# A change to a kernel

A Trainium2 kernel in raw Bass. Each change is traced through the code before it is run; then its result is given, and at the end why.

## The inputs

From the reference program:

~~~python
kernel_name = 'mk_decoder_postln_d2_seqx_r8_a5d8b7'
~~~

The reference program's inputs, by name, type and shape:

~~~text
x: float32 [8, 128, 512]
ctx_4096: float32 [8, 128, 512]
L0_attn_w1: float32 [512, 512]
L0_attn_w2: float32 [512, 512]
L0_attn_b2: float32 [512]
L0_attn_sparse_mask: float32 [512, 512]
L0_ffn_base_W: float32 [512, 512]
L0_ffn_router_W: float32 [8, 512]
L0_ffn_lora_A: float32 [8, 512, 16]
L0_ffn_lora_B: float32 [8, 16, 512]
L1_attn_in_proj_w: float32 [18560, 512]
L1_attn_conv_w: float32 [10240, 1, 4]
L1_attn_conv_b: float32 [10240]
L1_attn_dt_bias: float32 [128]
L1_attn_A_log: float32 [128]
L1_attn_D: float32 [128]
L1_attn_norm_w: float32 [8192]
L1_attn_out_proj_w: float32 [512, 8192]
L1_xattn_Wq: float32 [512, 4096]
L1_xattn_Wk: float32 [512, 1024]
L1_xattn_Wv: float32 [512, 1024]
L1_xattn_Wo: float32 [4096, 512]
L1_xattn_q_norm_w: float32 [128]
L1_xattn_k_norm_w: float32 [128]
L1_ffn_gate: float32 [8, 16]
L1_ffn_kernel: float32 [512, 512]
L1_ffn_bias: float32 [512]
L1_ffn_lora_A: float32 [16, 32, 512]
L1_ffn_lora_B: float32 [16, 512, 32]
L1_ffn_lora_A_shared: float32 [32, 512]
L1_ffn_lora_B_shared: float32 [512, 32]
~~~

## The kernel

This version passes the check below. Parts that the changes do not touch are left out, as marked.

~~~python
from contextlib import ExitStack
import concourse.bass as bass
from concourse import mybir
F32 = mybir.dt.float32
F32R = mybir.dt.float32r
ALU = mybir.AluOpType
ACT = mybir.ActivationFunctionType
AX = mybir.AxisListType
P = 128
NB = 8
S = 128
T = NB * S
D = 512
KD = D // P
HALF = T // 2
# ... lines 16 to 19 left out
HM, PM, NM, GM, KM = 128, 64, 128, 8, 4
INTER = HM * PM
JT = INTER // GM // P
HG = HM // GM
GATE0, HS0, B0T, C0T, DT0 = 0, 64, 128, 136, 144
NCONV = JT + 2
# ... lines 26 to 32 left out
START = 64
LAST = 6
class Core:
    def __init__(self, nc, ctx):
        self.nc, self.ctx, self.sems = nc, ctx, []
        sb = self.keep
# ... lines 39 to 41 left out
        self.ident = sb("ident", [P, P])
# ... lines 43 to 45 left out
        self.rstd = sb("rstd", [P, NB, 1])
        self.bank = [ctx.enter_context(nc.psum_tensor(f"bank{i}", [P, 512], F32)) for i in range(8)]
    def keep(self, name, shape, dt=F32):
        return self.ctx.enter_context(self.nc.sbuf_tensor(name, shape, dt))
    def sem(self, name):
        handle = self.nc.alloc_semaphore(name)
        self.sems.append(handle)
        return handle
# ... lines 54 to 60 left out
        self.sems = []
# ... lines 62 to 67 left out
        self.rstd = c.sem(tag + "_norm_rstd")
        self.normed = c.sem(tag + "_norm_normed")
        self.turned = c.sem(tag + "_norm_turned")
# ... lines 71 to 91 left out
        last = pe.transpose(bank[:, k * P:(k + 1) * P], c.X[:, b, k * P:(k + 1) * P], c.ident[:])
# ... lines 93 to 105 left out
def sems(c, prefix, names):
    return {n: c.sem(prefix + n) for n in names.split()}
def stage_masked_dense(c, x, w1, w2t, mask, b2, identity, nxt):
    nc = c.nc
    with ExitStack() as st:
        def sb(name, shape, dt=F32):
            return st.enter_context(nc.sbuf_tensor(name, shape, dt))
        W1 = sb("a_w1", [P, KD, D])
        W2 = sb("a_w2", [P, KD, D])
        MASK = sb("a_mask", [P, KD, D])
        B2 = sb("a_b2", [P, D])
        A = sb("a_attn", [P, KD, D])
        AH = sb("a_attn_hi", [P, KD, D], F32R)
        AL = sb("a_attn_lo", [P, KD, D], F32R)
# ... lines 120 to 253 left out
    def sb(name, shape, dt=F32):
        return st.enter_context(c.nc.sbuf_tensor(name, shape, dt))
    return dict(CTX=sb("b_ctx", [P, NB, D]), DFT=sb("b_dft", [P, 12 * P]), ctx=ctx, dft=dft)
def stage_autocorrelation(c, loaded, nxt):
    nc = c.nc
    with ExitStack() as st:
        def sb(name, shape, dt=F32):
            return st.enter_context(nc.sbuf_tensor(name, shape, dt))
# ... lines 262 to 268 left out
        NM, SUM, RS = sb("b_negmax", [P, 4]), sb("b_sum", [P, 4]), sb("b_rsum", [P, 4])
# ... lines 270 to 282 left out
        with nc.Block() as block:
# ... lines 284 to 386 left out
            def _(v):
# ... lines 388 to 436 left out
                for b in range(NB):
# ... lines 438 to 441 left out
                    if b:
                        v.wait_ge(q["out_ready"], b)
                    for i, (t, w) in enumerate(((AV, 5), (BV, 6), (BV, 5), (AV, 6))):
                        v.tensor_tensor(PR[:, i, :], t[:], c.bank[w][:, :], ALU.mult).then_inc(q["products"], 1)
# ... lines 446 to 449 left out
                    v.wait_ge(q["out_ready"], b + 1)
                    v.tensor_tensor(c.X[:, b, :], c.X[:, b, :], c.bank[7][:, :], ALU.add).then_inc(s.summed, 1)
# ... lines 452 to 457 left out
NR = E0 * R0 + E0
def routed_weights(c, st, base_t, router_lora_a, lora_b):
    def sb(name, shape, dt=F32):
        return st.enter_context(c.nc.sbuf_tensor(name, shape, dt))
    return dict(W=sb("c_w", [P, KD, D]), WH=sb("c_w_hi", [P, KD, D], F32R), WL=sb("c_w_lo", [P, KD, D], F32R),
                A=sb("c_a", [P, KD, NR]), AH=sb("c_a_hi", [P, KD, NR], F32R), AL=sb("c_a_lo", [P, KD, NR], F32R),
                B=sb("c_b", [P, D]), base_t=base_t, router_lora_a=router_lora_a, lora_b=lora_b)
def stage_routed_lora(c, w):
    nc = c.nc
    WH, WL, AH, AL, B = w["WH"], w["WL"], w["AH"], w["AL"], w["B"]
    with ExitStack() as st:
        def sb(name, shape, dt=F32):
            return st.enter_context(nc.sbuf_tensor(name, shape, dt))
        L, LR = sb("c_logits", [P, NB, 16]), sb("c_less2", [P, NB, 16])
        M, M2 = sb("c_max", [P, NB, 8]), sb("c_max2", [P, NB, 8])
        NM, SUM, RS = sb("c_negmax", [P, NB]), sb("c_sum", [P, NB]), sb("c_rsum", [P, NB])
        EX, WD = sb("c_exp", [P, NB, E0]), sb("c_wd", [P, NB, E0])
        MID, MT = sb("c_mid", [P, 2, P]), sb("c_mid_t", [P, 2, P])
        q = sems(c, "c_", "const low_ready logits max max2 negmax exp less2 picked rsum scaled mid "
                          "mt_ready mt_copied out_ready")
        s = NormSems(c, "c")
        with nc.Block() as block:
            @block.tensor
            def _(pe):
# ... lines 482 to 490 left out
                for b in range(NB):
# ... lines 492 to 497 left out
                    pe.transpose(c.bank[5][:, 0:P], MID[:, b % 2, :], c.ident[:]).then_inc(q["mt_ready"], 1)
# ... lines 499 to 504 left out
                    pe.matmul(c.bank[2 + b % 2][:, :], MT[:, b % 2, :], B[:], start=False,
                              stop=True).then_inc(q["out_ready"], 1)
# ... lines 507 to 510 left out
            def _(act):
                def exp(b):
                    act.wait_ge(q["negmax"], b + 1)
                    act.activation(EX[:, b, :], L[:, b, 0:E0], ACT.Exp, bias=NM[:, b:b + 1]).then_inc(q["exp"], 1)
                exp(0)
                for b in range(NB):
                    if b + 1 < NB:
                        exp(b + 1)
                    act.wait_ge(q["mt_ready"], b + 1)
                    if b >= 2:
                        act.wait_ge(q["out_ready"], b - 1)
                    act.activation(MT[:, b % 2, :], c.bank[5][:, 0:P], ACT.Copy).then_inc(q["mt_copied"], 1)
# ... lines 523 to 526 left out
            def _(pool):
                pool.memset(L[:], NEG).then_inc(q["const"], 1)
# ... lines 529 to 531 left out
            def _(v):
                def route(b):
# ... lines 534 to 539 left out
                    v.tensor_scalar(NM[:, b:b + 1], M[:, b, 0:1], -1.0, None, ALU.mult).then_inc(q["negmax"], 1)
# ... lines 541 to 545 left out
                    v.wait_ge(q["exp"], b + 1)
                    v.scalar_tensor_tensor(WD[:, b, :], LR[:, b, 0:E0], TAKEN, EX[:, b, :], ALU.is_le, ALU.mult,
# ... lines 548 to 551 left out
                    v.tensor_scalar(WD[:, b, :], WD[:, b, :], RS[:, b:b + 1], SCALING0, ALU.mult,
                                    ALU.mult).then_inc(q["scaled"], 1)
# ... lines 554 to 556 left out
                    v.tensor_tensor(MID[:, b % 2, :].rearrange("p (e r) -> p e r", e=E0),
                                    low[:, 0:E0 * R0].rearrange("p (e r) -> p e r", e=E0),
                                    WD[:, b, :].rearrange("p (e o) -> p e o", o=1).broadcast_to([P, E0, R0]),
                                    ALU.mult).then_inc(q["mid"], 1)
                v.wait_ge(q["const"], 1)
                route(0)
                for b in range(NB):
# ... lines 564 to 567 left out
                    v.wait_ge(q["out_ready"], b + 1)
                    v.tensor_tensor(c.X[:, b, :], c.X[:, b, :], c.bank[2 + b % 2][:, :], ALU.add).then_inc(s.summed, 1)
                    norm_moments(c, v, s, b)
                    if b >= 2:
                        turned_lo(c, v, s, b - 2, c.bank[4])
                norm_apply(c, v, s, NB - 1)
                turned_lo(c, v, s, NB - 2, c.bank[4])
                turned_lo(c, v, s, NB - 1, c.bank[4])
def stage_mixer_dt(c, m, w_dt, dt_bias, a_log, params, rows):
    nc = c.nc
    with ExitStack() as st:
        def sb(name, shape, dt=F32):
# ... lines 580 to 589 stand in the diff
                sp.dma_start(W[:], w_dt.rearrange("p (k n) -> p k n", k=KD)).then_inc(q["in_"], 16)
# ... lines 591 to 597 stand in the diff
            def _(pe):
                pe.wait_ge(q["w_lo"], 1)
                for h in range(2):
                    for k in range(KD):
                        t = slice(h * HALF, (h + 1) * HALF)
                        last = three_pass(pe, c.bank[h][:, :], WH[:, k, :], WL[:, k, :], c.XH[:, k, t],
# ... lines 604 to 621 stand in the diff
                act.activation(EX[:], N[:], ACT.Exp, scale=-1.0).then_inc(q["exp"], 1)
                act.wait_ge(q["one"], 1)
# ... lines 624 to 637 stand in the diff
                v.tensor_tensor(WL[:], W[:], WH[:].bitcast(F32), ALU.subtract).then_inc(q["w_lo"], 1)
                for h in range(2):
                    v.wait_ge(q["x_ready"], h + 1)
                    v.tensor_scalar(U[:, h * HALF:(h + 1) * HALF], c.bank[h][:, :], BIAS[:], None,
                                    ALU.add).then_inc(q["u"], 1)
                v.wait_ge(q["exp"], 1)
                v.tensor_scalar(N[:], EX[:], 1.0, None, ALU.add).then_inc(q["one"], 1)
                v.wait_ge(q["log"], 1)
                v.scalar_tensor_tensor(N[:], N[:], -1.0, EX[:], ALU.add, ALU.subtract).then_inc(q["rest"], 1)
                v.wait_ge(q["inverse"], 1)
                v.wait_ge(q["rest"], 1)
                v.tensor_tensor(Z[:], Z[:], N[:], ALU.mult).then_inc(q["ratio"], 1)
                v.wait_ge(q["ratio"], 1)
                v.tensor_tensor(LN[:], LN[:], Z[:], ALU.subtract).then_inc(q["ratio"], 1)
                v.wait_ge(q["ratio"], 2)
# ... lines 653 to 671 stand in the diff
        def sb(name, shape, dt=F32):
            return st.enter_context(nc.sbuf_tensor(name, shape, dt))
        WR = sb("d_w", [P, WSLOT, KD, P])
# ... lines 675 to 696 stand in the diff
            return i if i < 2 else 1 + i // 2
        def is_gate(i):
            return i >= 3 and i % 2 == 1
        def wait_w_used(eng, g, i):
            if i < 0:
                g, i = g - 1, i + LPG
            if is_gate(i):
                eng.wait_ge(q["gate_ready"], START + g * (2 * JT) + 2 * ((i - 3) // 2) + 2)
            else:
                eng.wait_ge(q["conv_ready"], START + g * (2 * NCONV) + 2 * conv_item(i) + 2)
        def proj_bank(i, h):
            return c.bank[(0, 6)[i % 2] + h]
        def tokens(h):
            return slice(h * HALF, (h + 1) * HALF)
        def heads(ap, b0, j):
            return ap[:, b0:b0 + 4, 2 * j:2 * j + 2].rearrange("p b (h o) -> p b h o", o=1)\
                .broadcast_to([P, 4, 2, PM])
        WO_AFTER = {2: (0, 1), 3: (2,), 4: (3,), 5: (4,), 6: (5,), 7: (6, 7)}
        with nc.Block() as block:
            @block.sync
            def _(sp):
                def weight(g, i):
                    sp.wait_ge(q["w_split"], START + g * LPG + i - WSLOT + 1)
                    sp.dma_start(WR[:, i % WSLOT, :, :], w_groups[bass.ds(g, 1), i, :, :]
                                 .rearrange("o p (k n) -> p (o k) n", k=KD)).then_inc(w_in[i % WSLOT], 16)
                def group(g):
                    weight(g, 0)
                    weight(g, 1)
                    for j in range(JT):
# ... lines 726 to 734 stand in the diff
                                         .rearrange("o p n -> p (o n)")).then_inc(wo_in[i % 2], 16)
                group(0)
                with sp.Fori(1, GM) as g:
                    group(g)
            @block.tensor
            def _(pe):
                def project(g, i):
                    pe.wait_ge(q["w_split"], START + g * LPG + i + 1)
                    w = i % WSLOT
                    if i == 5:
                        pe.wait_ge(q["acc"], START + g * NB)
                    for h in range(2):
                        p, pg = (i - 2, g) if i >= 2 else (LPG + i - 2, g - 1)
                        if is_gate(p):
                            pe.wait_ge(q["gate"], START + pg * (2 * JT) + (p - 3) + h + 1)
                        else:
                            pe.wait_ge(q["tap"], START + 3 * (pg * (2 * NCONV) + 2 * conv_item(p) + h + 1))
                        for k in range(KD):
                            last = three_pass(pe, proj_bank(i, h)[:, :], WH[:, w, k, :], WL[:, w, k, :],
                                              c.XH[:, k, tokens(h)], c.XL[:, k, tokens(h)],
                                              k == 0, k == KD - 1)
                        last.then_inc(q["gate_ready"] if is_gate(i) else q["conv_ready"], 1)
                def cb(g):
                    pe.wait_ge(q["silu"], START + g * (2 * NCONV) + 4)
                    pe.wait_ge(q["skip"], START + 2 * g * JT)
                    for h in range(2):
# ... lines 761 to 764 left out
                        last.then_inc(q["cb_ready"], 1)
                def turn_hs(g, j):
                    for h in range(2):
                        pe.wait_ge(q["silu"], START + g * (2 * NCONV) + 2 * (2 + j) + h + 1)
                        pe.wait_ge(q["xdt"], START + 2 * (g * JT + j - 1) + h + 1)
                        for b in range(4 * h, 4 * h + 4):
                            last = pe.transpose(c.bank[4 + h][:, (b % 4) * P:(b % 4 + 1) * P],
                                                HS[:, j % 2, b * S:(b + 1) * S], c.ident[:])
                        last.then_inc(q["hs_turned"], 1)
                def scan(g, j):
                    if j == 0:
                        pe.wait_ge(q["var"], START + g * NB)
                    for h in range(2):
                        pe.wait_ge(q["scores"], START + 2 * (g * JT + j) + h + 1)
                        pe.wait_ge(q["xdt"], START + 2 * (g * JT + j) + h + 1)
                        pe.wait_ge(q["skip"], START + 2 * (g * JT + j - 1) + h + 1)
                        for b in range(4 * h, 4 * h + 4):
# ... lines 782 to 788 stand in the diff
                    pe.wait_ge(q["gate"], START + (g + 1) * (2 * JT) + (0 if last_group else 2))
                    for b in range(NB):
                        pe.wait_ge(q["acc"], START + g * NB + b - 1)
                        for j in range(JT):
                            if j % 4 == 0:
                                pe.wait_ge(q["g_lo"], START + 2 * (g * NB + b) + j // 4 + 1)
                            x = (j // 4) % 2
                            last = three_pass(pe, c.bank[6 + b % 2][:, :], GH[:, x, j % 4, :], GL[:, x, j % 4, :],
                                              WOH[:, j, :], WOL[:, j, :], j == 0, j == JT - 1)
                            if j % 4 == 3:
                                last.then_inc(q["out_ready"], 1)
                        if b == 0:
                            pe.wait_ge(q["skip"], START + 2 * (g + 1) * JT)
                            if not last_group:
                                pe.wait_ge(q["cb"], START + 2 * (g + 2))
                        pe.wait_ge(q["sq_sum"], START + g * NB + b + 1)
                        pe.wait_ge(q["var"], START + g * NB + b)
                        pe.matmul(c.bank[2][:, 2 * b:2 * b + 2], SQS[:, b % 2, :], m["ONE2"][:], start=True,
                                  stop=True).then_inc(q["ssq_ready"], 1)
                        if last_group and b >= 3:
                            turn(c, pe, s, b - 3, c.bank[4])
                def group(g, last_group=False):
# ... lines 811 to 815 left out
                    if not last_group:
                        project(g + 1, 0)
                    scan(g, JT - 1)
                    if not last_group:
# ... lines 820 to 822 left out
                        cb(g + 1)
                        turn_hs(g + 1, 0)
                    out(g, last_group)
# ... lines 826 to 828 left out
                cb(0)
                project(0, 3)
                turn_hs(0, 0)
                with pe.Fori(0, GM - 1) as g:
                    group(g)
                group(GM - 1, True)
# ... lines 835 to 837 left out
            def _(act):
                def w_hi(g, i):
# ... lines 840 to 842 left out
                    act.activation(WH[:, i % WSLOT, :, :], WR[:, i % WSLOT, :, :], ACT.Copy).then_inc(q["w_hi"], 1)
                def wo_hi(g, i):
                    act.wait_ge(q["wo_scaled"], START + g * JT + i + 1)
                    act.wait_ge(q["out_ready"], START + 2 * g * NB)
                    act.activation(WOH[:, i, :], WOR[:, i % 2, :], ACT.Copy).then_inc(q["wo_hi"], 1)
                def evac(g, i):
                    n = conv_item(i)
                    for h in range(2):
                        act.wait_ge(q["conv_ready"], START + g * (2 * NCONV) + 2 * n + h + 1)
                        if n == 0 and h == 0:
                            act.wait_ge(q["conv_par"], START + g + 1)
                        if i < 2:
                            act.wait_ge(q["cb_ready"], START + 2 * g)
                            dst = BC[:, i, tokens(h)]
                        else:
                            j = n - 2
                            act.wait_ge(q["skip"], START + 2 * (g * JT + j - 1))
                            dst = HS[:, j % 2, tokens(h)]
                        act.activation(dst, proj_bank(i, h)[:, :], ACT.Identity, bias=PC[:, n, KM:KM + 1],
                                       scale=PC[:, n, KM - 1:KM]).then_inc(q["evac"], 1)
                def silu(g, i):
                    n = conv_item(i)
                    for h in range(2):
                        act.wait_ge(q["tap"], START + 3 * (g * (2 * NCONV) + 2 * n + h + 1))
                        dst = BC[:, i, tokens(h)] if i < 2 else HS[:, (n - 2) % 2, tokens(h)]
                        act.activation(dst, dst, ACT.Silu).then_inc(q["silu"], 1)
                def gate(g, j):
                    for h in range(2):
# ... lines 871 to 881 stand in the diff
                    for x in range(2):
                        act.wait_ge(q["out_ready"], START + 2 * (g * NB + b - 1) + x + 1)
                        act.activation(GH[:, x, :, :], GT[:, 4 * x:4 * x + 4, b * S:(b + 1) * S],
                                       ACT.Copy).then_inc(q["g_hi"], 1)
                def gated_sq(g, b):
                    act.wait_ge(q["sq_sum"], START + g * NB + b)
                    act.activation(SQ[:, :, :], GT[:, :, b * S:(b + 1) * S], ACT.Square).then_inc(q["g_sq"], 1)
                def group(g, last_group=False):
                    for j in range(JT - 1):
                        i = 4 + 2 * j
                        w_hi(g, i + 1)
                        evac(g, i)
                        if i + 2 < LPG:
                            w_hi(g, i + 2)
                        elif not last_group:
                            w_hi(g + 1, 0)
                        silu(g, i)
# ... lines 899 to 905 stand in the diff
                        w_hi(g + 1, 2)
                        evac(g + 1, 1)
                        w_hi(g + 1, 3)
                        evac(g + 1, 2)
                    gated_hi(g, 0)
                    if not last_group:
                        silu(g + 1, 0)
                        silu(g + 1, 1)
# ... lines 914 to 920 stand in the diff
                        gated_sq(g, b)
                        if last_group and b >= 4:
                            turned_hi(c, act, s, b - 4, c.bank[4])
                for i in range(3):
                    w_hi(0, i)
                evac(0, 0)
                w_hi(0, 3)
                silu(0, 0)
                evac(0, 1)
                w_hi(0, 4)
                silu(0, 1)
# ... lines 932 to 938 stand in the diff
                for b in range(NB - 4, NB):
                    turned_hi(c, act, s, b, c.bank[4])
            @block.gpsimd
            def _(pool):
                def w_lo(g, i):
                    w = i % WSLOT
                    pool.wait_ge(q["w_hi"], START + g * LPG + i + 1)
                    pool.tensor_tensor(WL[:, w, :, :], WR[:, w, :, :], WH[:, w, :, :].bitcast(F32),
                                       ALU.subtract).then_inc(q["w_split"], 1)
                def wo(g, i):
                    if i == 0:
                        pool.wait_ge(q["wo_split"], START + g * JT)
                        pool.tensor_copy(PN[:], m["PAR"][:, bass.ds(g, 1), NCONV * (KM + 1) + JT:]
                                         .rearrange("p o n -> p (o n)")).then_inc(q["nw"], 1)
                        pool.wait_ge(q["nw"], START + g + 1)
                    pool.wait_ge(wo_in[i % 2], 16 * (g * (JT // 2) + i // 2 + 1))
                    pool.tensor_tensor(WOR[:, i % 2, :], WOR[:, i % 2, :], PN[:, i:i + 1].broadcast_to([P, D]),
                                       ALU.mult).then_inc(q["wo_scaled"], 1)
# ... lines 957 to 970 stand in the diff
                        pool.tensor_tensor(GL[:, x, :, :], GT[:, 4 * x:4 * x + 4, b * S:(b + 1) * S],
                                           GH[:, x, :, :].bitcast(F32), ALU.subtract).then_inc(q["g_lo"], 1)
                def rstd(g, b):
                    pool.wait_ge(q["var"], START + g * NB + b + 1)
                    pool.tensor_tensor(RV[:, b:b + 1], VAR[:, b:b + 1], c.mhalf[:, 0:1], ALU.pow).then_inc(q["rstd"], 1)
                def group(g, last_group=False):
# ... lines 977 to 983 stand in the diff
                            w_lo(g + 1, 0)
                        for k in WO_AFTER.get(j + 1, ()):
                            wo(g, k)
# ... lines 987 to 993 stand in the diff
                        w_lo(g + 1, 4)
                    for b in range(1, NB + 1):
# ... lines 996 to 1007 stand in the diff
                norm_rstd(c, pool, s, NB - 1)
            @block.vector
            def _(v):
# ... lines 1011 to 1024 stand in the diff
                def conv(g, i):
                    n = conv_item(i)
                    for h in range(2):
                        item = g * (2 * NCONV) + 2 * n + h
                        dst = BC[:, i, tokens(h)] if i < 2 else HS[:, (n - 2) % 2, tokens(h)]
                        dst = dst.rearrange("p (b t) -> p b t", b=4)
                        src = proj_bank(i, h)[:, :].rearrange("p (b t) -> p b t", b=4)
                        v.wait_ge(q["evac"], START + item + 1)
                        for back in range(1, KM):
                            if back > 1:
                                v.wait_ge(q["tap"], START + 3 * item + back - 1)
                            v.scalar_tensor_tensor(dst[:, :, back:], src[:, :, :S - back],
# ... lines 1037 to 1053 stand in the diff
                        v.wait_ge(q["y_ready"], START + 2 * (g * JT + j - 1) + h + 1)
# ... lines 1055 to 1068 stand in the diff
                        v.wait_ge(q["g_lo"], START + 2 * g * NB)
                        v.wait_ge(q["g_sq"], START + g * NB)
                    for h in range(2):
                        n = 2 * (g * JT + j) + h
                        gt = GT[:, j, tokens(h)]
                        v.wait_ge(q["y_ready"], START + n + 1)
                        v.scalar_tensor_tensor(gt, HS[:, j % 2, tokens(h)], PD[:, j:j + 1], c.bank[2 + h][:, :],
                                               ALU.mult, ALU.add).then_inc(q["skip"], 1)
                        v.wait_ge(q["skip"], START + n + 1)
                        v.wait_ge(q["gate"], START + n + 1)
                        v.tensor_tensor(gt, gt, GATE[:, j % 2, tokens(h)], ALU.mult).then_inc(q["gated"], 1)
                def acc(g, last_group):
                    for b in range(NB + 1):
                        if b < NB:
                            v.wait_ge(q["g_sq"], START + g * NB + b + 1)
                            v.wait_ge(q["ssq_ready"], START + g * NB + b - 1)
                            v.tensor_reduce(SQS[:, b % 2, :], SQ[:].rearrange("p j t -> p t j"), AX.X, ALU.add)\
                             .then_inc(q["sq_sum"], 1)
                        if b:
                            v.wait_ge(q["rstd"], START + g * NB + b)
                            v.wait_ge(q["out_ready"], START + 2 * (g * NB + b))
                            v.scalar_tensor_tensor(c.X[:, b - 1, :], c.bank[6 + (b - 1) % 2][:, :], RV[:, b - 1:b],
                                                   c.X[:, b - 1, :], ALU.mult, ALU.add).then_inc(q["acc"], 1)
                        if b and last_group:
                            v.wait_ge(q["acc"], START + g * NB + b)
# ... lines 1094 to 1096 left out
                        if last_group and 4 <= b < NB:
                            turned_lo(c, v, s, b - 4, c.bank[4])
                        if b < NB:
                            v.wait_ge(q["ssq_ready"], START + g * NB + b + 1)
                            v.wait_ge(q["rstd"], START + g * NB + b)
                            v.tensor_scalar(VAR[:, b:b + 1], c.bank[2][:, 2 * b:2 * b + 1], 1.0 / (JT * P), 1e-5,
                                            ALU.mult, ALU.add).then_inc(q["var"], 1)
                        if last_group and b >= 2:
# ... lines 1105 to 1137 stand in the diff
                norm_apply(c, v, s, NB - 1)
                for b in range(NB - 4, NB):
# ... lines 1140 to 1154 stand in the diff
def stage_cross_attention(c, ctx_dram, w_heads, norm_w):
    nc = c.nc
    NI = 2 + 2 * GQ
    K_ITEM, V_ITEM, Q_ITEM, O_ITEM = 2, 3, (0, 1, 4, 5), 6
    NQ = 2 * GQ
    with ExitStack() as st:
        def sb(name, shape, dt=F32):
            return st.enter_context(nc.sbuf_tensor(name, shape, dt))
        CH, CL = sb("e_ctx_hi", [P, KD, T], F32R), sb("e_ctx_lo", [P, KD, T], F32R)
        KH, KL = sb("e_k_hi", [P, 2, KV], F32R), sb("e_k_lo", [P, 2, KV], F32R)
        VH, VL = sb("e_v_hi", [P, 4, 2, HD], F32R), sb("e_v_lo", [P, 4, 2, HD], F32R)
        QH, QL = sb("e_q_hi", [P, GQ, T], F32R), sb("e_q_lo", [P, GQ, T], F32R)
# ... lines 1167 to 1170 left out
        SQ = sb("e_q_sq", [P, 2, HALF])
# ... lines 1172 to 1176 left out
        NW = sb("e_norm_w", [P, 2])
        ONES = sb("e_ones", [P, 2])
        RQ = sb("e_rq", [P, GQ * NB])
        MX, NM, SUM, RS = (sb("e_" + n, [P, 2, GQ]) for n in "mx nm sum rs".split())
        w_in = [c.sem(f"e_w_in{i}") for i in range(2)]
        ctx_in = [c.sem(f"e_ctx_in{b}") for b in range(2)]
        const = c.sem("e_const")
        ct = sems(c, "e_ctx_", "turned hi lo")
        q = sems(c, "e_", "w_hi w_split kv_proj k_sq k_var k_rk k_norm k_turned k_hi k_lo v_hi v_lo q_proj q_sq "
                          "q_hi q_lo q_ssq q_var rq scored max negmax exp rsum probs pt_ready pt_hi pt_lo o_ready "
                          "o_hi o_lo out_ready acc")
# ... lines 1188 to 1197 left out
        def half(n):
            return slice((n % 2) * HALF, (n % 2 + 1) * HALF)
        with nc.Block() as block:
            @block.sync
            def _(sp):
                sp.dma_start(NW[:], norm_w).then_inc(const, 16)
                for b in range(NB):
                    if b >= 2:
                        sp.wait_ge(ct["turned"], b - 1)
                    sp.dma_start(CTX[:, b % 2, :], ctx_dram[b]).then_inc(ctx_in[b % 2], 16)
                def turn_(kh):
                    for i in range(NI):
                        sp.wait_ge(q["w_split"], START + kh * NI + i - 1)
                        sp.dma_start(WR[:, i % 2, :], w_heads[bass.ds(kh, 1), i, :, :]
# ... lines 1212 to 1215 left out
            def _(pe):
                for b in range(NB):
# ... lines 1218 to 1220 left out
                    for k in range(KD):
                        last = pe.transpose(c.bank[6 + b % 2][:, k * P:(k + 1) * P], CTX[:, b % 2, k * P:(k + 1) * P],
                                            c.ident[:])
                    last.then_inc(ct["turned"], 1)
# ... lines 1225 to 1237 left out
                def q_ssq(kh, n):
                    pe.wait_ge(q["q_sq"], START + kh * NQ + n + 1)
                    if n == 0:
                        pe.wait_ge(q["exp"], START + 4 * kh * NB)
                    elif n % 2 == 0:
                        pe.wait_ge(q["q_var"], START + kh * GQ + n // 2)
                    for i in range(4):
                        col = 2 * ((n // 2) * NB + (n % 2) * 4 + i)
                        last = pe.matmul(c.bank[2][:, col:col + 2], SQ[:, n % 2, i * P:(i + 1) * P], ONES[:],
                                         start=True, stop=True)
                    last.then_inc(q["q_ssq"], 1)
                def project_kv(kh, b):
# ... lines 1250 to 1258 left out
                    for i, (hi, lo) in enumerate(((CH, CL), (c.XH, c.XL))):
# ... lines 1260 to 1263 left out
                def turn_k(kh, b):
                    pe.wait_ge(q["k_norm"], START + kh * NB + b + 1)
                    pe.wait_ge(q["v_lo"], START + kh * NB + b + 1)
                    for i in range(2):
                        last = pe.transpose(kv_bank(b)[:, i * P:(i + 1) * P], KN[:, b % 2, i, :], c.ident[:])
                    last.then_inc(q["k_turned"], 1)
                def score(kh, b):
# ... lines 1271 to 1274 left out
                    pe.wait_ge(q["exp"], START + 4 * (kh * NB + b))
# ... lines 1276 to 1368 left out
            def _(act):
# ... lines 1370 to 1374 left out
                def w_hi(kh, i):
# ... lines 1376 to 1385 left out
                def evac_q(kh, n):
# ... lines 1387 to 1390 left out
                    act.activation(QH[:, n // 2, half(n)], c.bank[n % 2][:, :], ACT.Copy,
                                   scale=NW[:, 0:1]).then_inc(q["q_hi"], 1)
# ... lines 1393 to 1406 left out
                def exp(kh, b):
                    act.wait_ge(q["negmax"], START + kh * NB + b + 1)
                    act.wait_ge(q["pt_ready"], START + 2 * (kh * NB + b - 1))
                    act.wait_ge(q["rsum"], START + kh * NB + b - 1)
                    for h in range(GQ):
                        col = h * NB + b
                        act.activation(PR[:, b % 2, h, :], c.bank[2 + h // 2][:, (h % 2) * KV:(h % 2 + 1) * KV],
                                       ACT.Exp, bias=NM[:, b % 2, h:h + 1], scale=RQ[:, col:col + 1],
                                       accum_out=SUM[:, b % 2, h:h + 1]).then_inc(q["exp"], 1)
# ... lines 1416 to 1482 left out
            def _(pool):
                pool.memset(ONES[:], 1.0).then_inc(const, 1)
                def w_lo(kh, i):
# ... lines 1486 to 1530 left out
            def _(v):
# ... lines 1532 to 1601 left out
                def acc(kh, b, last):
# ... lines 1603 to 1613 left out
                def turned(*batches):
# ... lines 1615 to 1688 left out
def stage_mixed_lora(c, kern, bias, gate, sel, lora_a, lora_b, a_shared_t, b_shared_t, out):
# ... lines 1690 to 1692 left out
    with ExitStack() as st:
        def sb(name, shape, dt=F32):
            return st.enter_context(nc.sbuf_tensor(name, shape, dt))
        W = sb("f_w", [P, KD, D])
        WH, WL = sb("f_w_hi", [P, KD, D], F32R), sb("f_w_lo", [P, KD, D], F32R)
        BIAS = sb("f_bias", [P, D])
# ... lines 1699 to 1797 left out
                v.tensor_tensor(WL[:], W[:], WH[:].bitcast(F32), ALU.subtract).then_inc(q["w_lo"], 1)
# ... lines 1799 to 1845 left out
def layout(inputs, np):
# ... lines 1847 to 1867 left out
    skip = np.repeat(g["L1_attn_D"], PM).reshape(GM, JT, P)
# ... lines 1869 to 1896 left out
~~~

## The check

Each version is built for the chip and then run in the instruction-level simulator with its race detector on. The run must end, and the outputs must be finite and agree with the reference within bounds. A version can fail by a data race, a semaphore race, a deadlock, NaN or inf, wrong values, a read of memory that it has not written, or a refusal by the build. The simulator fills memory that was never written with NaN and refuses most reads of bytes that still belong to an earlier tile. The race detector takes semaphore waits and drains, with what follows from them, as order. Queue order serves between TensorE's matmuls and transposes, except in the row-tile case below; on another engine it does not order a compute instruction's write after an earlier compute instruction's read, whatever the distance. It also counts as data races, when nothing orders them, two engines on one PSUM bank and 32-partition quadrant, reads included; two matmuls from different row tiles of one tiling mode into one bank and quadrant; and two Pool instructions in which different Q7 cores both read or both write the same 16 partitions, the cores being counted from each operand's start partition. A wait on an engine's compute instruction covers its earlier compute instructions. Most reads of SBUF or PSUM bytes last written under another tensor's name are refused, padding included.

## Change 1, to the kernel above

~~~diff
--- before.py
+++ after.py
@@ -580,10 +580,10 @@
             return st.enter_context(nc.sbuf_tensor(name, shape, dt))
         W = sb("d0_w", [P, KD, P])
         WH, WL = sb("d0_w_hi", [P, KD, P], F32R), sb("d0_w_lo", [P, KD, P], F32R)
-        BIAS, A, ONES = sb("d0_bias", [P, 1]), sb("d0_a", [P, 1]), sb("d0_ones", [P, S])
+        BIAS, A, NA = sb("d0_bias", [P, 1]), sb("d0_a", [P, 1]), sb("d0_neg_a", [P, 1])
         U, N, EX, LN, Z = (sb("d0_" + n, [P, T]) for n in "u n e l z".split())
-        q = sems(c, "d0_", "in_ const w_hi w_lo x_ready u abs exp one log inverse rest ratio dt a adt sums "
-                           "stored turned copied")
+        q = sems(c, "d0_", "in_ const w_hi w_lo x_ready u abs exp one log inverse rest ratio dt a neg_a decay "
+                           "cut stored turned copied")
         with nc.Block() as block:
             @block.sync
             def _(sp):
@@ -591,7 +591,7 @@
                 sp.dma_start(BIAS[:], dt_bias.rearrange("(p o) -> p o", o=1)).then_inc(q["in_"], 16)
                 sp.dma_start(A[:], a_log.rearrange("(p o) -> p o", o=1)).then_inc(q["in_"], 16)
                 sp.dma_start(m["PAR"][:], params).then_inc(q["in_"], 16)
-                sp.wait_ge(q["sums"], NB)
+                sp.wait_ge(q["cut"], 1)
                 sp.dma_start(rows, N[:]).then_inc(q["stored"], 16)
                 sp.wait_ge(q["stored"], 16)
             @block.tensor
@@ -604,18 +604,18 @@
                                           c.XL[:, k, t], k == 0, k == KD - 1)
                     last.then_inc(q["x_ready"], 1)
                 pe.wait_ge(q["dt"], 1)
-                for i, src in enumerate((EX, N)):
-                    if i:
-                        pe.wait_ge(q["sums"], NB)
-                    for b in range(NB):
-                        last = pe.transpose(c.bank[2 + 2 * i + b // 4][:, (b % 4) * P:(b % 4 + 1) * P],
-                                            src[:, b * S:(b + 1) * S], c.ident[:])
+                for h in range(2):
+                    for b in range(4 * h, 4 * h + 4):
+                        last = pe.transpose(c.bank[2 + h][:, (b % 4) * P:(b % 4 + 1) * P],
+                                            EX[:, b * S:(b + 1) * S], c.ident[:])
                     last.then_inc(q["turned"], 1)
             @block.scalar
             def _(act):
                 act.wait_ge(q["in_"], 64)
                 act.activation(WH[:], W[:], ACT.Copy).then_inc(q["w_hi"], 1)
                 act.activation(A[:], A[:], ACT.Exp).then_inc(q["a"], 1)
+                act.wait_ge(q["a"], 1)
+                act.activation(NA[:], A[:], ACT.Copy, scale=-1.0).then_inc(q["neg_a"], 1)
                 act.wait_ge(q["u"], 2)
                 act.activation(N[:], U[:], ACT.Abs).then_inc(q["abs"], 1)
                 act.wait_ge(q["abs"], 1)
@@ -624,14 +624,20 @@
                 act.activation(LN[:], N[:], ACT.Ln).then_inc(q["log"], 1)
                 act.wait_ge(q["log"], 1)
                 act.activation(Z[:], LN[:], ACT.Exp, scale=-1.0).then_inc(q["inverse"], 1)
+                act.wait_ge(q["neg_a"], 1)
+                act.wait_ge(q["dt"], 1)
+                act.activation(N[:], EX[:], ACT.Exp, scale=NA[:, 0:1]).then_inc(q["decay"], 1)
             @block.gpsimd
             def _(pool):
-                pool.memset(ONES[:], 1.0).then_inc(q["const"], 1)
                 pool.memset(m["ONE2"][:], 1.0).then_inc(q["const"], 1)
                 pool.memset(m["MASK"][:], 1.0).then_inc(q["const"], 1)
-                pool.wait_ge(q["const"], 3)
+                pool.wait_ge(q["const"], 2)
                 pool.affine_select(out=m["MASK"][:], in_=m["MASK"][:], compare_op=ALU.is_ge, fill=0.0, base=0,
                                    pattern=[[1, S]], channel_multiplier=-1).then_inc(q["const"], 1)
+                pool.tensor_copy(m["DELTA"][:].rearrange("p (n t) -> p n t", t=P), c.ident[:]
+                                 .rearrange("p (o t) -> p o t", o=1).broadcast_to([P, 8, P])).then_inc(q["const"], 1)
+                pool.wait_ge(q["decay"], 1)
+                pool.memset(N[:].rearrange("p (b t) -> p b t", b=NB)[:, :, 0:1], 0.0).then_inc(q["cut"], 1)
             @block.vector
             def _(v):
                 v.wait_ge(q["w_hi"], 1)
@@ -653,19 +659,10 @@
                 v.scalar_tensor_tensor(U[:], U[:], 0.0, LN[:], ALU.max, ALU.add).then_inc(q["ratio"], 1)
                 v.wait_ge(q["ratio"], 3)
                 v.tensor_scalar(EX[:], U[:], 100.0, 0.0, ALU.min, ALU.max).then_inc(q["dt"], 1)
-                v.wait_ge(q["dt"], 1)
-                v.wait_ge(q["a"], 1)
-                v.tensor_scalar(Z[:], EX[:], A[:], -1.0, ALU.mult, ALU.mult).then_inc(q["adt"], 1)
-                v.wait_ge(q["adt"], 1)
-                v.wait_ge(q["const"], 4)
-                for b in range(NB):
-                    v.tensor_tensor_scan(N[:, b * S:(b + 1) * S], ONES[:], Z[:, b * S:(b + 1) * S], 0.0,
-                                         ALU.mult, ALU.add).then_inc(q["sums"], 1)
-                for i, dst in enumerate((m["DTT"], m["ACT"])):
-                    v.wait_ge(q["turned"], i + 1)
-                    for h in range(2):
-                        v.tensor_copy(dst[:, 4 * h:4 * h + 4, :].rearrange("p b h -> p (b h)"),
-                                      c.bank[2 + 2 * i + h][:, :]).then_inc(q["copied"], 1)
+                for h in range(2):
+                    v.wait_ge(q["turned"], h + 1)
+                    v.tensor_copy(m["DTT"][:, 4 * h:4 * h + 4, :].rearrange("p b h -> p (b h)"),
+                                  c.bank[2 + h][:, :]).then_inc(q["copied"], 1)
 def stage_mixer(c, m, w_groups, wo_groups, rows):
     nc = c.nc
     with ExitStack() as st:
@@ -675,22 +672,22 @@
         WH, WL = sb("d_w_hi", [P, WSLOT, KD, P], F32R), sb("d_w_lo", [P, WSLOT, KD, P], F32R)
         HS, GATE = sb("d_hs", [P, 2, T]), sb("d_gate", [P, 2, T])
         BC, GM_ = sb("d_bc", [P, 2, T]), sb("d_cb", [P, T])
-        R = sb("d_decay", [P, 2, 2, T])
+        R = sb("d_decay", [P, 2, 2, 2, HALF])
         XDT = sb("d_xdt", [P, NB, P])
         SQ, SQS = sb("d_sq", [P, JT, S]), sb("d_sq_sum", [P, 2, S])
         GT = sb("d_gated", [P, JT, T])
         GH, GL = sb("d_gated_hi", [P, 2, 4, S], F32R), sb("d_gated_lo", [P, 2, 4, S], F32R)
         WOR = sb("d_wo", [P, 2, D])
         WOH, WOL = sb("d_wo_hi", [P, JT, D], F32R), sb("d_wo_lo", [P, JT, D], F32R)
-        ACG, DTG = sb("d_acg", [P, NB, HG]), sb("d_dtg", [P, NB, HG])
+        DTG = sb("d_dtg", [P, NB, HG])
         PC, PD, PN = sb("d_conv", [P, NCONV, KM + 1]), sb("d_d", [P, JT]), sb("d_nw", [P, JT])
         VAR, RV = sb("d_var", [P, NB]), sb("d_rstd", [P, NB])
         w_in = [c.sem(f"d_w_in{i}") for i in range(WSLOT)]
         wo_in = [c.sem(f"d_wo_in{i}") for i in range(2)]
-        rows_in = [c.sem(f"d_rows_in{i}") for i in range(2)]
+        rows_in = [[c.sem(f"d_rows_in{i}{h}") for h in range(2)] for i in range(2)]
         q = sems(c, "d_", "w_hi w_split wo_scaled wo_hi wo_split nw conv_par d_par tok_par conv_ready gate_ready "
-                          "cb_ready clamped hs_turned y_ready out_ready ssq_ready evac silu gate exp "
-                          "g_hi g_sq sq_sum tap cb diff xdt scores skip gated var acc g_lo rstd")
+                          "cb_ready decay hs_turned y_ready out_ready ssq_ready evac silu gate "
+                          "g_hi g_sq sq_sum tap cb xdt scores skip gated var acc g_lo rstd")
         c.begin_at_start(q)
         s = NormSems(c, "d")
         def conv_item(i):
@@ -726,9 +723,9 @@
                         weight(g, 2 + 2 * j)
                         weight(g, 3 + 2 * j)
                         sp.wait_ge(q["y_ready"], START + 2 * (g * JT + j - 1))
-                        sp.dma_start(R[:, j % 2, :, :].rearrange("p h t -> p (h t)"),
-                                     rows[bass.ds(g, 1), j, :].broadcast_to([P, 2 * T])
-                                     ).then_inc(rows_in[j % 2], 16)
+                        for h in range(2):
+                            sp.dma_start(R[:, j % 2, h, :, :], rows[bass.ds(g, 1), j, :, tokens(h)]
+                                         .broadcast_to([P, 2, HALF])).then_inc(rows_in[j % 2][h], 16)
                         for i in WO_AFTER.get(j, ()):
                             sp.wait_ge(q["wo_split"], START + g * JT + i - 1)
                             sp.dma_start(WOR[:, i % 2, :], wo_groups[bass.ds(g, 1), i, :, :]
@@ -782,7 +779,7 @@
                             for e in range(2):
                                 last = pe.matmul(c.bank[2 + h][e * PM:(e + 1) * PM, (b % 4) * S:(b % 4 + 1) * S],
                                                  XDT[:, b, e * PM:(e + 1) * PM],
-                                                 R[:, j % 2, e, b * S:(b + 1) * S], start=True, stop=True)
+                                                 R[:, j % 2, h, e, (b % 4) * S:(b % 4 + 1) * S], start=True, stop=True)
                         last.then_inc(q["y_ready"], 1)
                 def out(g, last_group):
                     pe.wait_ge(q["wo_split"], START + (g + 1) * JT)
@@ -871,11 +868,6 @@
                         act.wait_ge(q["gate_ready"], START + g * (2 * JT) + 2 * j + h + 1)
                         act.wait_ge(q["gated"], START + 2 * (g * JT + j - 1))
                         act.activation(GATE[:, j % 2, tokens(h)], proj_bank(3, h)[:, :], ACT.Silu).then_inc(q["gate"], 1)
-                def exp(g, j):
-                    for h in range(2):
-                        act.wait_ge(q["clamped"], START + 2 * (g * JT + j) + h + 1)
-                        r = R[:, j % 2, :, tokens(h)]
-                        act.activation(r, r, ACT.Exp).then_inc(q["exp"], 1)
                 def gated_hi(g, b):
                     if b == 0:
                         act.wait_ge(q["gated"], START + 2 * (g + 1) * JT)
@@ -899,7 +891,6 @@
                         gate(g, j + 1)
                         for k in WO_AFTER.get(j + 1, ()):
                             wo_hi(g, k)
-                        exp(g, j + 1)
                     if not last_group:
                         w_hi(g + 1, 1)
                         evac(g + 1, 0)
@@ -914,7 +905,6 @@
                         silu(g + 1, 2)
                         w_hi(g + 1, 4)
                         gate(g + 1, 0)
-                        exp(g + 1, 0)
                     gated_sq(g, 0)
                     for b in range(1, NB):
                         gated_hi(g, b)
@@ -932,7 +922,6 @@
                 evac(0, 2)
                 silu(0, 2)
                 gate(0, 0)
-                exp(0, 0)
                 with act.Fori(0, GM - 1) as g:
                     group(g)
                 group(GM - 1, True)
@@ -957,14 +946,14 @@
                     pool.wait_ge(q["wo_hi"], START + g * JT + i + 1)
                     pool.tensor_tensor(WOL[:, i, :], WOR[:, i % 2, :], WOH[:, i, :].bitcast(F32),
                                        ALU.subtract).then_inc(q["wo_split"], 1)
-                def diff(g, j):
-                    pool.wait_ge(rows_in[j % 2], 16 * (g * (JT // 2) + j // 2 + 1))
+                def scores(g, j, halves=(0, 1)):
                     if j == 0:
-                        pool.wait_ge(q["tok_par"], START + 2 * g + 2)
-                    for h in range(2):
-                        r = R[:, j % 2, :, tokens(h)].rearrange("p e (b t) -> p e b t", b=4)
-                        a = ACG[:, 4 * h:4 * h + 4, 2 * j:2 * j + 2].rearrange("p b (e o) -> p e b o", o=1)
-                        pool.tensor_tensor(r, r, a.broadcast_to([P, 2, 4, S]), ALU.subtract).then_inc(q["diff"], 1)
+                        pool.wait_ge(q["cb"], START + 2 * g + 2)
+                    for h in halves:
+                        pool.wait_ge(q["decay"], START + 2 * (g * JT + j) + h + 1)
+                        r = R[:, j % 2, h, :, :]
+                        pool.tensor_tensor(r, r, GM_[:, tokens(h)].rearrange("p (o t) -> p o t", o=1)
+                                           .broadcast_to([P, 2, HALF]), ALU.mult).then_inc(q["scores"], 1)
                 def gated_lo(g, b):
                     for x in range(2):
                         pool.wait_ge(q["g_hi"], START + 2 * (g * NB + b) + x + 1)
@@ -977,7 +966,7 @@
                     for j in range(JT - 1):
                         i = 4 + 2 * j
                         w_lo(g, i + 1)
-                        diff(g, j + 1)
+                        scores(g, j + 1)
                         if i + 2 < LPG:
                             w_lo(g, i + 2)
                         elif not last_group:
@@ -987,7 +976,6 @@
                     if not last_group:
                         w_lo(g + 1, 1)
                         w_lo(g + 1, 2)
-                        diff(g + 1, 0)
                         w_lo(g + 1, 3)
                     gated_lo(g, 0)
                     if not last_group:
@@ -996,12 +984,14 @@
                         if b < NB:
                             gated_lo(g, b)
                         rstd(g, b - 1)
+                        if not last_group and b in (2, 3):
+                            scores(g + 1, 0, (b - 2,))
                         if last_group and b >= 2:
                             norm_rstd(c, pool, s, b - 2)
                 for i in range(4):
                     w_lo(0, i)
-                diff(0, 0)
                 w_lo(0, 4)
+                scores(0, 0)
                 with pool.Fori(0, GM - 1) as g:
                     group(g)
                 group(GM - 1, True)
@@ -1011,14 +1001,12 @@
                 def tables(g):
                     v.wait_ge(q["evac"], START + g * (2 * NCONV))
                     v.wait_ge(q["tap"], START + 3 * g * (2 * NCONV))
-                    v.wait_ge(q["diff"], START + 2 * g * JT)
                     v.wait_ge(q["xdt"], START + 2 * g * JT)
                     v.tensor_copy(PC[:].rearrange("p n k -> p (n k)"), m["PAR"][:, bass.ds(g, 1), 0:NCONV * (KM + 1)]
                                   .rearrange("p o n -> p (o n)")).then_inc(q["conv_par"], 1)
-                    v.tensor_copy(ACG[:], m["ACT"][:, :, bass.ds(g * HG, HG)]).then_inc(q["tok_par"], 1)
                     v.tensor_copy(DTG[:], m["DTT"][:, :, bass.ds(g * HG, HG)]).then_inc(q["tok_par"], 1)
                     v.wait_ge(q["conv_par"], START + g + 1)
-                    v.wait_ge(q["tok_par"], START + 2 * g + 2)
+                    v.wait_ge(q["tok_par"], START + g + 1)
                 def skip_table(g):
                     v.tensor_copy(PD[:], m["PAR"][:, bass.ds(g, 1), NCONV * (KM + 1):NCONV * (KM + 1) + JT]
                                   .rearrange("p o n -> p (o n)")).then_inc(q["d_par"], 1)
@@ -1037,17 +1025,18 @@
                                                    PC[:, n, KM - 1 - back:KM - back], dst[:, :, back:],
                                                    ALU.mult, ALU.add).then_inc(q["tap"], 1)
                 def cb_mask(g):
+                    v.wait_ge(q["scores"], START + 2 * g * JT)
                     for h in range(2):
                         v.wait_ge(q["cb_ready"], START + 2 * g + h + 1)
                         v.tensor_tensor(GM_[:, tokens(h)].rearrange("p (b t) -> p b t", b=4),
                                         c.bank[2 + h][:, :].rearrange("p (b t) -> p b t", b=4),
                                         m["MASK"][:].rearrange("p (o t) -> p o t", o=1).broadcast_to([P, 4, S]),
                                         ALU.mult).then_inc(q["cb"], 1)
-                def clamp(g, j):
+                def decay(g, j):
                     for h in range(2):
-                        v.wait_ge(q["diff"], START + 2 * (g * JT + j) + h + 1)
-                        r = R[:, j % 2, :, tokens(h)]
-                        v.tensor_scalar(r, r, 0.0, None, ALU.min).then_inc(q["clamped"], 1)
+                        v.wait_ge(rows_in[j % 2][h], 16 * (g * (JT // 2) + j // 2 + 1))
+                        r = R[:, j % 2, h, :, :].rearrange("p e t -> p (e t)")
+                        v.tensor_tensor_scan(r, r, m["DELTA"][:], 0.0, ALU.mult, ALU.add).then_inc(q["decay"], 1)
                 def xdt(g, j):
                     for h in range(2):
                         v.wait_ge(q["hs_turned"], START + 2 * (g * JT + j) + h + 1)
@@ -1055,14 +1044,6 @@
                         v.tensor_tensor(XDT[:, 4 * h:4 * h + 4, :].rearrange("p b (e n) -> p b e n", e=2),
                                         c.bank[4 + h][:, :].rearrange("p (b e n) -> p b e n", b=4, e=2),
                                         heads(DTG, 4 * h, j), ALU.mult).then_inc(q["xdt"], 1)
-                def scores(g, j):
-                    if j == 0:
-                        v.wait_ge(q["cb"], START + 2 * g + 2)
-                    for h in range(2):
-                        v.wait_ge(q["exp"], START + 2 * (g * JT + j) + h + 1)
-                        r = R[:, j % 2, :, tokens(h)]
-                        v.tensor_tensor(r, r, GM_[:, tokens(h)].rearrange("p (o t) -> p o t", o=1)
-                                        .broadcast_to([P, 2, HALF]), ALU.mult).then_inc(q["scores"], 1)
                 def gated(g, j):
                     if j == 0:
                         v.wait_ge(q["d_par"], START + g + 1)
@@ -1105,33 +1086,30 @@
                             norm_apply(c, v, s, b - 2)
                 def group(g, last_group=False):
                     for j in range(JT - 1):
+                        decay(g, j + 1)
                         conv(g, 4 + 2 * j)
-                        clamp(g, j + 1)
                         gated(g, j)
                         xdt(g, j + 1)
-                        scores(g, j + 1)
                     if not last_group:
+                        decay(g + 1, 0)
                         tables(g + 1)
                         conv(g + 1, 0)
                     gated(g, JT - 1)
                     if not last_group:
                         conv(g + 1, 1)
                         conv(g + 1, 2)
-                        clamp(g + 1, 0)
                         v.wait_ge(q["skip"], START + 2 * (g + 1) * JT)
                         skip_table(g + 1)
                         cb_mask(g + 1)
                         xdt(g + 1, 0)
-                        scores(g + 1, 0)
                     acc(g, last_group)
                 tables(0)
                 skip_table(0)
+                decay(0, 0)
                 for i in range(3):
                     conv(0, i)
-                clamp(0, 0)
                 cb_mask(0)
                 xdt(0, 0)
-                scores(0, 0)
                 with v.Fori(0, GM - 1) as g:
                     group(g)
                 group(GM - 1, True)
@@ -1140,15 +1118,15 @@
                     turned_lo(c, v, s, b, c.bank[4])
 def layer1_mixer(c, a):
     nc = c.nc
-    rows = nc.dram_tensor("running_sums", (GM, JT, 2 * T), F32).ap()
+    rows = nc.dram_tensor("token_decays", (GM, JT, 2, T), F32).ap()
     with ExitStack() as st:
         def sb(name, shape):
             return st.enter_context(nc.sbuf_tensor(name, shape, F32))
-        m = dict(DTT=sb("m_dt", [P, NB, HM]), ACT=sb("m_sums", [P, NB, HM]),
-                 PAR=sb("m_par", [P, GM, NCONV * (KM + 1) + 2 * JT]), MASK=sb("m_mask", [P, S]),
+        m = dict(DTT=sb("m_dt", [P, NB, HM]),
+                 DELTA=sb("m_delta", [P, 2 * HALF]), PAR=sb("m_par", [P, GM, NCONV * (KM + 1) + 2 * JT]), MASK=sb("m_mask", [P, S]),
                  ONE2=sb("m_one2", [P, 2]))
         stage_mixer_dt(c, m, a["L1_w_dt"], a["L1_attn_dt_bias"], a["L1_attn_A_log"], a["L1_params"],
-                       rows.rearrange("g j (e t) -> (g j e) t", e=2))
+                       rows.rearrange("g j e t -> (g j e) t"))
         c.end_stage()
         stage_mixer(c, m, a["L1_w_groups"], a["L1_wo_groups"], rows)
         c.end_stage()
~~~

### Trace

1. Hunks in order.
   - stage_mixer_dt names: ONES out, NA `[P,1]` in; semaphores adt and sums out, neg_a, decay and cut in.
   - sync: the store of N waits on cut.
   - tensor: only EX is transposed, into banks 2 and 3, with one `turned` per half.
   - scalar: NA = -A, then N = Exp(EX * NA).
   - gpsimd: const count 2, DELTA filled, column 0 of each block of N zeroed.
   - vector: the scan and the ACT copies go.
   - stage_mixer: R becomes slot, half, head, 512; ACG out; rows_in becomes 2x2; diff, clamped and exp out, decay in.
   - sync issues two DMAs per j. PE indexes R by half. Act loses `exp`. Pool trades `diff` for `scores`. DVE trades `clamp` and `scores` for `decay`; tables and cb_mask change their waits.
   - layer1_mixer: rows is (GM, JT, 2, T); ACT out, DELTA in.

2. Arithmetic. Does the scan give the old decay? Old: exp(min(cum[t]-cum[p],0)), masked. New: state = d[t]*state + DELTA[p,t], with d[t]=exp(-a*dt[t]) and d=0 at t=0 of each block. For t<p the state is 0, at t=p it is 1, and for t>p it is the product of d[p+1..t], which is exp(cum[t]-cum[p]). The flattened row is e=0 (four blocks) then e=1 (four blocks). Each block starts with d=0, so the state resets at each block and across e. DELTA has 8*128 = 1024 = 2*HALF columns. dt lies in 0..100, so d is at most 1; no overflow. The values agree.

3. Stage dt, N and EX. `act.wait_ge(q["dt"], 1)` precedes the write of N. Vector's readers of N (the Z product) come before dt, and a wait covers earlier instructions. Scalar's own Ln read is covered by its wait on log. EX as dt is read by PE and ACT and not written again. NA is read after `act.wait_ge(q["neg_a"], 1)`, and A after its wait on a. A's load is covered by in_ at 64, the full count of four DMAs.

4. Pool there: two memsets, wait for const 2, affine_select on MASK, then DELTA from c.ident, which PE also only reads. The memset on `[:, :, 0:1]` waits decay 1; the store waits cut 1, which follows decay through Pool. Then `stored` 16. All operands are SBUF, all start at partition 0, so no core mixing arises. A semaphore race on const? The only wait is Pool's own at 2, with later increments issued after it.

5. Banks: vector copies bank 2 after turned 1 while PE writes bank 3; different banks. Bank 3 is read after turned 2.

6. Space: ACT 8*128*4 = 4096 bytes out, DELTA 1024*4 = 4096 in. R stays 4096 words. ACG frees 512 bytes, ONES 512, NA adds a little. No growth of note. Mixer semaphores: +2 for rows_in, three names out, one in; net zero. The tensor d_decay shares a name with a semaphore, as d_gate and d_cb do in the kernel that builds, so the names live apart.

7. DMA shapes: `rows[bass.ds(g, 1), j, :, tokens(h)]` is [1,2,512], broadcast to [128,2,512]; the destination matches. Store: (g j e) = 8*8*2 = 128 rows, matching the heads on N's partitions, and head 2j+e agrees with DTG's columns.

8. R slot reuse. The DMA for j waits y_ready START+2*(g*8+j-1). At g=0, j=2 that is START+2: scan 0, both halves. That scan waited for scores 0, which waited for decay 0. At g=1, j=0: START+14, scan (0,6), the last user of slot 0. So DMA, DVE, Pool and PE form one chain. Counts: four DMAs per slot and half per group; at g=1, j=6 the wait is 16*(4+3+1)=128, the eighth. The ninth is issued only after that scan, so no other increment can fill the wait.

9. GM_ reuse. cb_mask(1) waits scores START+16: eight items, two halves, all of group 0's Pool reads. `scores(1,0)` waits cb START+4. Later j follow on the same queue with that wait behind them. PE's scan (1,0) overwrites bank 2, read by cb_mask; the wait on scores carries cb with it.

10. Deadlock, inner loop. At vector iteration j, decay(j+1) needs the DMA behind y_ready START+2*(g*8+j), i.e. scan j-1. gated(j-1), already issued, waited for that. Pool's scores(j+1) needs only decay(j+1). On sync, the weights before it need w_split up to an item i-WSLOT. The value of WSLOT is left out; three fits the prologue (w_hi 0..2, then evac 0 before w_hi 3). At three, weight 5+2j needs item 2+2j, split earlier by Pool.

11. Deadlock, boundary. decay(g+1,0) now stands before tables, conv(g+1,0) and gated(g,7). Its DMA needs scan (g,6), done by gated(g,6). Sync first passes wo 7 (split of item 5, Pool iteration 5) and weight(g+1,3), which at three slots needs w_lo(g+1,0): Pool iteration 6 after scores(g,7), whose decay is done. Its w_hi(g+1,0) follows evac(g,16), which conv(g,16) already passed on vector. No edge leads back to what decay holds up.

12. scores(g+1,0) on Pool at b=2 and 3. It needs cb_mask(g+1), before acc on vector; that needs scores(g,7), which Pool issued in iteration 6, and cb_ready, which PE issues before `out(g, last_group)`. g_lo for b=0..2 goes out before. For those b, PE's out does not wait for scores of g+1. Prologue: scores(0,0) follows w_lo(0,4) and waits cb 2; vector reaches cb_mask(0) after decay(0,0), whose DMA needs only w_split START+1. Nothing circular.

13. Orders lost with the removed waits. tables no longer waits diff, but ACG is gone; DTG's reader is xdt, still waited, and tok_par now steps once per group, matching `START + g + 1`. HS, BC, GATE, GT and VAR hazards rest on skip, cb_ready, gated, g_lo, g_sq and rstd, all still printed. Act's exp guarded only R. Some PE group lines are left out; the printed ones name no removed semaphore.

14. Operands: the in-place scan has two SBUF inputs at partition 0 and no PSUM. Pool's scores touch R and GM_ only; the Trainium skill says GpSimd cannot reach PSUM, and neither lies there.

15. Weighing: no fault was found. The riskiest new access is Pool's in-place product on R and its read of GM_. It is closed by the decay wait and, at j = 0, the cb wait before it, by `v.wait_ge(q["scores"], START + 2 * g * JT)` in cb_mask, and by y_ready before the next DMA. What remains is the hidden PE order and builder rules. A pass is forecast.

Verdict before the run: it passes the check (chance of passing: 88 in 100).

### Result

The version passed the check. It also gave the right result on a Trainium2 chip.

## Why change 1 passed

A near version failed with a semaphore race:

~~~text
SemaphoreRace: DVE (I-6693) waits for semaphore $105 d_rows_in0 >= 16, which can be met by SP (I-2380) (incremented it to 16) and also by SP (I-2381) (incremented it to 32): on hardware the wait may pass after either.
~~~

From that version to this one:

~~~diff
--- before.py
+++ after.py
@@ -685,5 +685,5 @@
         w_in = [c.sem(f"d_w_in{i}") for i in range(WSLOT)]
         wo_in = [c.sem(f"d_wo_in{i}") for i in range(2)]
-        rows_in = [c.sem(f"d_rows_in{i}") for i in range(2)]
+        rows_in = [[c.sem(f"d_rows_in{i}{h}") for h in range(2)] for i in range(2)]
         q = sems(c, "d_", "w_hi w_split wo_scaled wo_hi wo_split nw conv_par d_par tok_par conv_ready gate_ready "
                           "cb_ready decay hs_turned y_ready out_ready ssq_ready evac silu gate "
@@ -726,5 +726,5 @@
                         for h in range(2):
                             sp.dma_start(R[:, j % 2, h, :, :], rows[bass.ds(g, 1), j, :, tokens(h)]
-                                         .broadcast_to([P, 2, HALF])).then_inc(rows_in[j % 2], 16)
+                                         .broadcast_to([P, 2, HALF])).then_inc(rows_in[j % 2][h], 16)
                         for i in WO_AFTER.get(j, ()):
                             sp.wait_ge(q["wo_split"], START + g * JT + i - 1)
@@ -1035,5 +1035,5 @@
                 def decay(g, j):
                     for h in range(2):
-                        v.wait_ge(rows_in[j % 2], 32 * (g * (JT // 2) + j // 2) + 16 * h + 16)
+                        v.wait_ge(rows_in[j % 2][h], 16 * (g * (JT // 2) + j // 2 + 1))
                         r = R[:, j % 2, h, :, :].rearrange("p e t -> p (e t)")
                         v.tensor_tensor_scan(r, r, m["DELTA"][:], 0.0, ALU.mult, ALU.add).then_inc(q["decay"], 1)
~~~

The easiest place to break is the loading of R. Each j now issues two DMAs, one per half, with no wait between them, and `decay` consumes each half separately. The line that holds it is `rows_in = [[c.sem(f"d_rows_in{i}{h}") for h in range(2)] for i in range(2)]`, with `.then_inc(rows_in[j % 2][h], 16)` and the wait `16 * (g * (JT // 2) + j // 2 + 1)`. Each semaphore has one DMA in flight. The next on that slot and half is issued only after `sp.wait_ge(q["y_ready"], START + 2 * (g * JT + j - 1))`, and that scan depends on scores and decay, hence on the earlier wait.

The near version put both halves on `rows_in[j % 2]` and waited for `32 * (g * (JT // 2) + j // 2) + 16 * h + 16`. At g=0, j=0, h=0 that is 16. The message names this wait on d_rows_in0 and two increments, I-2380 to 16 and I-2381 to 32; likely the two half loads of j=0.

The deciding rule is in the message and in the Trainium skill's DMA page: a DMA's 16 comes as increments from engines that finish independently, so two DMAs on one semaphore can reach 16 before the first has landed. The scan could then read stale bytes of half 0. Such harm from the near version on a chip is not run.

The trace in hindsight. The forecast was right. Step 8 decided it: four DMAs per slot and half per group, so g=1, j=6 waits for 16*8=128, and the ninth load needs y_ready START+30, scan (1,6). It did not spell out that both halves of one j are in flight together and that the `[h]` index keeps them apart, and step 15 ranked Pool's product on R as riskier.

Steps 10, 11 and part of 12 rested on WSLOT being three, which is left out; step 13 left some PE group lines open. The pass settles, for this build in the simulator, the doubts about deadlock, hidden PE order and builder rules. The separate chip run gave the right result.

To carry over. When one DMA is split into several that are issued without a wait between them, and consumers wait for each part, check that each part in flight has its own semaphore, and that the next load on that semaphore is issued only after the earlier wait has passed or after the increments that it counts have arrived.
